# A change to a kernel

A Trainium2 kernel in raw Bass. Each change is traced through the code before it is run; then its result is given, and at the end why.

## The inputs

From the reference program:

~~~python
kernel_name = 'mk_gnn_preln_d2_gnn_r8_10aee3'
~~~

The reference program's inputs, by name, type and shape:

~~~text
x: float32 [6250, 160]
src: int32 [106250]
dst: int32 [106250]
edge_attr_4: float32 [106250, 4]
edge_attr_64: float32 [106250, 64]
node_vec1: float32 [6250, 1]
L0_gnn_lin1_ws: float32 [64, 64]
L0_gnn_lin1_wv: float32 [32, 32]
L0_gnn_fc_w1: float32 [64, 64]
L0_gnn_fc_w2: float32 [64, 224]
L0_gnn_sc_ws: float32 [64, 96]
L0_gnn_sc_wv: float32 [32, 32]
L0_gnn_lin2_ws: float32 [96, 96]
L0_gnn_lin2_wv: float32 [128, 32]
L1_gnn_Wm_ss: float32 [64, 64]
L1_gnn_Wm_vv: float32 [32, 64]
L1_gnn_Wm_sv: float32 [64, 32]
L1_gnn_Wm_vs: float32 [32, 32]
L1_gnn_Lm_s: float32 [64, 64]
L1_gnn_Lm_v: float32 [32, 32]
L1_gnn_Wu_ss: float32 [64, 64, 64]
L1_gnn_Wu_vv: float32 [32, 32, 64]
L1_gnn_Wu_sv: float32 [64, 32, 32]
L1_gnn_Wu_vs: float32 [32, 64, 32]
L1_gnn_Lu_s: float32 [64, 64]
L1_gnn_Lu_v: float32 [32, 32]
~~~

## The kernel

This version passes the check below. Parts that the changes do not touch are left out, as marked.

~~~python
from contextlib import ExitStack
import concourse.bass as bass
from concourse import mybir
F32 = mybir.dt.float32
BF16 = mybir.dt.bfloat16
I32 = mybir.dt.int32
ALU = mybir.AluOpType
ACT = mybir.ActivationFunctionType
AX = mybir.AxisListType
ds = bass.ds
TE = 125
S, V = 64, 32
C = S + 3 * V
W5 = 2 * S + 3 * V
MSG = 2 * S + 9 * V
PRE = S + V + 3 * V
G = 5
BT = 2 * G
PAIRS = BT // 2
WIN = 16
GWIN = 64
MAPS = 5
MSG_BANKS = 5
TABLES = G
CB = 5
HIDA, HIDB = 3 * TE, 2 * TE
NC = 2 * TE
# ... lines 28 to 32 left out
def spread(ap, axis, n):
    ap = ap.unsqueeze(axis)
    shape = list(ap.shape)
    shape[axis] = n
    return ap.to_broadcast(shape)
def others(i):
    return (i + 1) % 3, (i + 2) % 3
class Chain:
    def __init__(self, engine, sem, base=0):
        self.engine, self.sem, self.base, self.n = engine, sem, base, 0
    def step(self, ins):
        self.n += 1
        ins.then_inc(self.sem, 1)
    def wait(self):
        self.engine.wait_ge(self.sem, self.base + self.n)
def build(nc, a):
# ... lines 49 to 56 left out
    d = dict(
        table0=dram("table0", [N, C]), own0=dram("own0", [N, PRE]),
        h1=dram("h1_d", [N, C]), kept1=dram("kept1", [N, C]), scalars1_t=dram("scalars1_t", [S, N]),
        maps1=dram("maps1", [N + WIN, MAPS, C]), sums1=[dram(f"sums1_{k}", [SR, C]) for k in range(TABLES)],
# ... lines 61 to 64 left out
    with ExitStack() as top:
        def sb(ctx, name, shape, dt=F32):
            return ctx.enter_context(nc.sbuf_tensor(name, shape, dt))
        def ps(ctx, name, shape, dt=F32):
# ... lines 69 to 82 left out
        with ExitStack() as edges:
# ... lines 84 to 99 left out
            with ExitStack() as layer:
                b = dict(
                    es=sb(layer, "es", [128, HIDA + HIDB]), hid=sb(layer, "hid", [128, HIDA + HIDB]),
                    fc1=sb(layer, "fc1", [128, 128]), fc2=sb(layer, "fc2", [128, 2, W5]),
                    w_s=sb(layer, "w_s", [128, S + V]), w_v=sb(layer, "w_v", [128, V]),
# ... lines 105 to 117 left out
            with ExitStack() as layer:
                b = dict(
                    src_rows=sb(layer, "src_rows", [TE, 2, G, TE], I32), same=sb(layer, "same", [TE, 2, G, TE]),
                    earlier=sb(layer, "earlier", [TE, G, TE]), before=sb(layer, "before", [TE, TE]),
# ... lines 122 to 133 left out
def setup_stage(nc, a, d, e, sems, ident, ident_b, n_pass, N, T, passes_max):
    q = sems("setup_", "iotas rows loaded chain found worst stored back")
    PG = T // BT
    with ExitStack() as ctx:
# ... lines 138 to 144 left out
        with nc.Block() as block:
# ... lines 146 to 175 left out
            def _(dve):
# ... lines 177 to 188 left out
                dve.tensor_reduce(lo[:, :, :], by_group, AX.X, ALU.min)
                chain.step(dve.tensor_reduce(hi[:, :, :], by_group, AX.X, ALU.max))
                chain.wait()
                chain.step(dve.tensor_reduce(glo[:, :], lo[:, :, :], AX.X, ALU.min))
                chain.wait()
                dve.tensor_tensor(misfit[0:PG, 0, :, :], hi[:, :, :], lo[:, :, :], ALU.subtract)
                chain.step(dve.tensor_tensor(off[:, :, :], lo[:, :, :], spread(glo[:, :], 2, G), ALU.subtract))
# ... lines 196 to 199 left out
                dve.tensor_reduce(worst[:, :], misfit[:, :, :, :].rearrange("p m h t -> p (m h t)"), AX.X, ALU.max) \
                    .then_inc(q["worst"], 1)
                dve.wait_ge(q["worst"], 2)
                dve.tensor_scalar(fits[:, :], worst_all[:, :], -1.0, 1.0, ALU.mult, ALU.add)
                chain.step(dve.tensor_scalar(passes_f[:, :], worst_all[0:1, :], float(passes_max - 1), 1.0,
                                             ALU.mult, ALU.add))
# ... lines 206 to 210 left out
def normalise(dve, chain, act_sem, sqrt_sem, n_act, x_in, t, x_s, x_v, h):
    chain.wait()
    chain.step(dve.tensor_reduce(t["mean"][:, :], x_in, AX.X, ALU.add))
    chain.wait()
    chain.step(dve.tensor_scalar(t["mean"][:, :], t["mean"][:, :], -1.0 / C, None, ALU.mult))
    chain.wait()
    chain.step(dve.tensor_tensor(t["centred"][:, :, :], x_in, spread(t["mean"][:, :], 2, C), ALU.add))
    chain.wait()
    chain.step(dve.tensor_tensor(t["square"][:, :, :], t["centred"][:, :, :], t["centred"][:, :, :], ALU.mult))
    chain.wait()
    chain.step(dve.tensor_reduce(t["var"][:, :], t["square"][:, :, :], AX.X, ALU.add))
    chain.wait()
    dve.tensor_scalar(t["var"][:, :], t["var"][:, :], 1.0 / C, EPS, ALU.mult, ALU.add).then_inc(act_sem, 1)
# ... lines 224 to 226 left out
    dve.tensor_tensor(h[:, :, 0:S], x_s, spread(t["inv"][:, :], 2, S), ALU.mult)
    return dve.tensor_tensor(h[:, :, S:C].rearrange("p b (i c) -> p b i c", i=3), x_v,
                             spread(spread(t["inv"][:, :], 2, 3), 3, V), ALU.mult)
# ... lines 230 to 233 left out
def project_stage(nc, a, d, sb_in, ps_in, sems, ident, N):
    q = sems("proj_", "loaded0 loaded1 weights chain var std normed h turned h_t mm out_a out_v stored0 stored1")
    BODY_BLOCKS = 2 * CB
    BODIES = N // (TE * BODY_BLOCKS)
    with ExitStack() as ctx:
# ... lines 239 to 250 left out
        turned = ps_in(ctx, "turned", [128, 2, 4, TE + 3])
        out_s, out_v = ps_in(ctx, "proj_s", [128, 2, 512]), ps_in(ctx, "proj_v", [128, 2, 512])
        x_dram, table_dram, own_dram = node_blocks(a["x"]), node_blocks(d["table0"]), node_blocks(d["own0"])
        loaded, stored = [q["loaded0"], q["loaded1"]], [q["stored0"], q["stored1"]]
        with nc.Block() as block:
# ... lines 256 to 282 left out
            def _(dve):
                dve.wait_ge(q["weights"], 48)
                dve.tensor_scalar(node_s[:, :], node_w[:, :], S ** -0.5, None, ALU.mult)
                dve.tensor_scalar(node_v[:, :], node_w[:, :], V ** -0.5, None, ALU.mult).then_inc(q["weights"], 1)
                dve.wait_ge(q["weights"], 49)
                with dve.Fori(0, BODIES) as i:
# ... lines 289 to 296 left out
                    for j in range(BODY_BLOCKS):
# ... lines 298 to 300 left out
                        dve.wait_ge(q["mm"], k + 1)
                        scale = node_v[:, ds(k, 1)]
                        dve.tensor_scalar(gather_rows[:, par, b, S:C], out_v[0:TE, j % 2, 0:96], scale, None, ALU.mult)
                        dve.tensor_scalar(own_rows[:, par, b, 96:192], out_v[0:TE, j % 2, 96:192], scale, None,
                                          ALU.mult).then_inc(q["out_v"], 1)
            @block.scalar
            def _(act):
                act.wait_ge(q["weights"], 49)
                with act.Fori(0, BODIES) as i:
# ... lines 310 to 315 left out
                    for j in range(BODY_BLOCKS):
                        par, b, k = j // CB, j % CB, BODY_BLOCKS * i + j
                        act.wait_ge(q["turned"], k + 1)
                        act.activation(h_t[0:S, j % 2, 0, :], turned[0:S, j % 2, 0, 0:TE], ACT.Copy)
                        act.activation(h_t[:, j % 2, 1, :], turned[0:96, j % 2, 1, 0:TE], ACT.Copy).then_inc(q["h_t"], 1)
                        if b == 0:
                            act.wait_ge(stored[par], 32 * i)
                        act.wait_ge(q["mm"], k + 1)
                        scale = node_s[:, ds(k, 1)]
                        act.activation(gather_rows[:, par, b, 0:S], out_s[0:TE, j % 2, 0:S], ACT.Copy, scale=scale)
                        act.activation(own_rows[:, par, b, 0:96], out_s[0:TE, j % 2, S:160], ACT.Copy, scale=scale) \
                            .then_inc(q["out_a"], 1)
            @block.tensor
            def _(pe):
                pe.wait_ge(q["weights"], 48)
                with pe.Fori(0, BODIES) as i:
                    for j in range(BODY_BLOCKS):
# ... lines 333 to 346 left out
                        pe.matmul(out_v[0:TE, j % 2, 0:192], h_t[:, j % 2, 1, :], w_v[:, :], start=True, stop=True) \
                            .then_inc(q["mm"], 1)
# ... lines 349 to 362 left out
def set_windows(dve, chain, s, e, NG):
    base = e["pass_base"]
    chain.step(dve.tensor_scalar(base[:, :], base[:, :], float(WIN), None, ALU.add))
    chain.wait()
    dve.tensor_scalar(e["tile_off_i"][:, :], e["tile_off"][:, :], e["fast"][0:1, :], None, ALU.mult)
    chain.step(dve.tensor_scalar(e["dst_rel"][:, :], e["tile_min"][:, :], base[0:TE, :], e["fast"][0:TE, :],
                                 ALU.subtract, ALU.mult))
    chain.step(dve.tensor_scalar(e["group_min_now"][:, :], e["group_min"][:, :], base[0:1, :], e["fast"][0:1, :],
                                 ALU.subtract, ALU.mult))
    chain.wait()
    dve.memset(e["group_base_i"][:, 0:1], 0)
    dve.tensor_scalar(e["group_base_i"][:, 1:NG + 1], e["group_min_now"][:, :], base[0:1, :], None, ALU.add)
# ... lines 375 to 377 left out
def pack_offsets(dve, chain, e, NG):
# ... lines 379 to 381 left out
    chain.step(dve.scalar_tensor_tensor(low, off[:, :, 1], 64.0, off[:, :, 0], ALU.mult, ALU.add))
    chain.step(dve.scalar_tensor_tensor(high, off[:, :, 4], 64.0, off[:, :, 3], ALU.mult, ALU.add))
    chain.wait()
    chain.step(dve.scalar_tensor_tensor(low, off[:, :, 2], 64.0 ** 2, low, ALU.mult, ALU.add))
    chain.step(dve.tensor_scalar(high, high, 64.0 ** 3, None, ALU.mult))
    chain.wait()
    chain.step(dve.tensor_tensor(e["packed_off"][:, :], low, high, ALU.bitwise_or))
def make_onehots(dve, chain, s, used, e, hot, i, g):
    now = ds(BT * i + G * g, G)
    dve.wait_ge(used, BT * i + G * g + G)
    chain.step(dve.tensor_tensor(hot[:, g, :, 0, :], spread(e["slots"][:, :], 1, G),
                                 spread(e["dst_rel"][:, now], 2, WIN), ALU.is_equal))
    chain.wait()
    dve.tensor_tensor(hot[:, g, :, 1:5, :], spread(hot[:, g, :, 0, :], 2, 4),
                      spread(e["attr"][:, now, :], 3, WIN), ALU.mult).then_inc(s["onehots"], 1)
def layer0_start(nc, a, d, sems, b, e):
    q = sems("w0_", "loaded scaled")
    cleared = sems("clear_", "cleared")["cleared"]
    with nc.Block() as block:
# ... lines 401 to 407 left out
        def _(act):
            for table in d["sums1"]:
                act.dma_start(table.rearrange("(p r) f -> p (r f)", p=128).rearrange("p (r f) -> p r f", r=8),
                              spread(e["zeros"][:, :], 1, 8)).then_inc(cleared, 16)
            N = d["h1"].shape[0]
            act.dma_start(d["maps1"][N:N + WIN, :, :], spread(e["zeros"][0:WIN, 0:C], 1, MAPS)).then_inc(cleared, 16)
            act.wait_ge(cleared, 16 * TABLES + 16)
# ... lines 415 to 419 left out
        def _(dve):
# ... lines 421 to 426 left out
            dve.tensor_scalar(b["w_s"][0:V, :], b["w_s"][0:V, :], K_S0 * 3 ** -0.5, None, ALU.mult)
            dve.tensor_scalar(b["w_s"][S:128, :], b["w_s"][S:128, :], K_S0, None, ALU.mult)
            dve.tensor_scalar(b["w_v"][0:96, :], b["w_v"][0:96, :], K_V0, None, ALU.mult)
            dve.tensor_scalar(b["w_v"][96:128, :], b["w_v"][96:128, :], K_V0 * 2 ** -0.5, None, ALU.mult)
def layer0_pass(nc, a, d, s, e, b, T):
# ... lines 432 to 435 left out
    OUT_S, OUT_V = HIDA + 9, HIDA + 9 + GWIN
    part_cols = [(0, 2 * S)] + [(2 * S + 3 * V * i, 3 * V) for i in range(3)]
    with nc.Block() as block:
# ... lines 439 to 458 left out
        def _(dve):
            chain = Chain(dve, s["based"])
            dve.sem_inc(s["products"], BT)
            dve.sem_inc(s["scattered"], BT)
# ... lines 463 to 468 left out
            def products(i, p):
# ... lines 470 to 474 left out
                dve.tensor_tensor(msg[:, two, 0:2 * S].rearrange("p t (w c) -> p t w c", w=2),
                                  w[0:TE, p % 3, :, 0:2 * S].rearrange("p t (w c) -> p t w c", w=2),
                                  spread(gathered[:, two, 0:S], 2, 2), ALU.mult)
                for t in range(2):
                    dve.tensor_tensor(
                        msg[:, 2 * p + t, 2 * S:MSG].rearrange("p (i w c) -> p i w c", i=3, w=3),
                        spread(w[0:TE, p % 3, t, 2 * S:W5].rearrange("p (w c) -> p w c", w=3), 1, 3),
                        spread(gathered[:, 2 * p + t, S:C].rearrange("p (i c) -> p i c", i=3), 2, 3),
                        ALU.mult).then_inc(s["products"], 1)
            def fold_group(count, par, ch):
                dve.wait_ge(s["evacuated"], count + 1)
                src = b["cross_in"]
                ch.step(dve.tensor_tensor(b["sum_s"][0:V, par, :], src[0:V, par, 0, 0, :], src[0:V, par, 1, 1, :],
                                          ALU.add))
                for c in range(3):
                    j, k = others(c)
                    dve.tensor_tensor(b["sum_v"][96:128, par, c, :], src[V:2 * V, par, j, k, :],
                                      src[V:2 * V, par, k, j, :], ALU.subtract)
                ch.wait()
                dve.tensor_tensor(b["sum_s"][0:V, par, :], b["sum_s"][0:V, par, :], src[0:V, par, 2, 2, :],
                                  ALU.add).then_inc(s["folded"], 1)
            def add_group(count):
# ... lines 497 to 500 left out
                dve.tensor_tensor(window, window, hm[0:96, OUT_S:OUT_S + 2 * GWIN].rearrange("p (k n) -> p k n", k=2),
                                  ALU.add).then_inc(s["added"], 1)
# ... lines 503 to 526 left out
        def _(act):
            act.sem_inc(s["evacuated"], 1)
# ... lines 529 to 534 left out
            def evacuate(i, g):
                act.wait_ge(s["scattered"], BT * i + G * g + G + BT)
                act.wait_ge(s["mapped"], 2 * i + g)
                act.activation(b["sum_v"][0:S, g, :, :], acc[0:S, g, 0, 1:4, :], ACT.Copy)
                act.activation(b["sum_s"][S:128, g, :], acc[S:128, g, 0, 0, :], ACT.Copy)
                act.activation(b["sum_v"][S:96, g, :, :], acc[S:96, g, 1:4, 0, :], ACT.Copy)
                act.activation(b["cross_in"][:, g, :, :, :], acc[0:64, g, 1:4, 1:4, :], ACT.Copy) \
# ... lines 542 to 549 left out
        def _(pe):
# ... lines 551 to 562 left out
            def begin_group(i, g):
                pe.wait_ge(s["evacuated"], 2 * i + g)
                for half in range(2):
                    pe.matmul(acc[:, g, 2 * half:2 * half + 2, :, :].rearrange("p c k n -> p (c k n)"),
# ... lines 567 to 571 left out
            def scatter(i, t, off):
                g, k = t // G, t % G
                pe.wait_ge(s["products"], BT * i + t + 1 + BT)
                for c, (col, m) in enumerate(part_cols):
                    mm = pe.matmul(acc[0:m, g, c, :, ds(off, WIN)], msg[:, t, col:col + m], hot[:, g, k, 1:5, :],
                                   start=False, stop=(k == G - 1), skip_group_check=True)
                mm.then_inc(s["scattered"], 1)
            def map_group(count, par, hid_act):
# ... lines 580 to 582 left out
                for c in range(3):
                    mm = pe.matmul(hm[V * c:V * c + V, OUT_V:OUT_V + GWIN], b["w_v"][:, :], b["sum_v"][:, par, c, :],
                                   start=True, stop=True)
                mm.then_inc(s["mapped"], 1)
# ... lines 587 to 626 left out
                dve.tensor_scalar(b["before"][:, :], order[:, :], 0.0, None, ALU.is_gt)
                dve.tensor_copy(b["spare"][:, :], number[:, :])
def layer1_pass(nc, a, d, s, e, b, T, N):
# ... lines 630 to 635 left out
    with nc.Block() as block:
# ... lines 637 to 664 left out
        def _(dve):
            chain = Chain(dve, s["based"])
            dve.sem_inc(s["turned"], BT)
            dve.sem_inc(s["idx_set"], 2)
            set_windows(dve, chain, s, e, T // G)
            chain.wait()
            with dve.Fori(0, BODIES) as i:
                ch = Chain(dve, s["chain"], 10 * i)
                for g in range(2):
# ... lines 674 to 676 left out
                    ch.step(dve.tensor_tensor(same[:, g, :, :], b["src_rows"][:, g, :, :], spread(src, 2, TE),
# ... lines 678 to 680 left out
                    ch.step(dve.tensor_tensor(b["earlier"][:, :, :], same[:, g, :, :], spread(b["before"][:, :], 1, G),
                                              ALU.mult))
                    ch.wait()
                    ch.step(dve.tensor_reduce(b["double"][:, :], b["earlier"][:, :, :], AX.X, ALU.max))
                    ch.wait()
                    ch.step(dve.scalar_tensor_tensor(b["shift"][:, :], src, b["spare"][:, :], b["double"][:, :],
                                                     ALU.subtract, ALU.mult))
# ... lines 688 to 693 left out
        def _(pe):
# ... lines 695 to 707 left out
            pe.sem_inc(s["msg_mm"], BT)
# ... lines 709 to 715 left out
        def _(act):
            def turned_rows(i, t):
                act.wait_ge(s["turned"], BT * i + t + 1 + BT)
                act.wait_ge(s["msg_mm"], BT * i + t - 1 + BT)
                act.activation(turned[:, t % 2, :], turned_ps[0:rows, t % 2, 0:TE], ACT.Copy) \
                    .then_inc(s["turned_out"], 1)
            def message_rows(i, t):
                act.wait_ge(s["msg_mm"], BT * i + t + 1 + BT)
                act.wait_ge(s["gathered"][t], 16 * i)
                act.activation(msg[:, t, :], msg_ps[0:TE, t % MSG_BANKS, 0:C], ACT.Copy).then_inc(s["msg_out"], 1)
            act.sem_inc(s["turned_out"], 2)
            act.sem_inc(s["msg_out"], MSG_BANKS)
# ... lines 728 to 734 left out
        def _(pool):
            for i in range(BODIES):
                for t in range(BT):
# ... lines 738 to 741 left out
                    if t >= TABLES:
                        pool.wait_ge(s["gathered"][t - TABLES], 16 * i + 16)
                    elif i > 0:
                        pool.wait_ge(s["gathered"][t + TABLES], 16 * i)
                    pool.indirect_dma_start(d["sums1"][t % TABLES][:, :],
                                            bass.IndirectOffsetOnAxis(ap=e["idx_now"][:, g, k:k + 1], axis=0),
                                            msg[:, t, :], None, compute_op=ALU.add) \
                        .then_inc(s["gathered"][t], 16)
            end_of_pool_dmas(pool, s, T)
def middle_stage(nc, a, d, sb_in, ps_in, sems, ident, ident_b, agg_t, N):
    q = sems("mid_", "mark loaded0 loaded1 weights chain copied back pre sig gated var std normed h casts rests kept turned "
                     "h_t lin added turned_b parts stored0 stored1 mapped maps_stored0 maps_stored1")
# ... lines 754 to 756 left out
    with ExitStack() as ctx:
# ... lines 758 to 765 left out
        parts = sb_in(ctx, "parts", [TE, 2, CB, 5, 3, V], BF16)
# ... lines 767 to 770 left out
        back, turned = ps_in(ctx, "back", [128, 512]), ps_in(ctx, "turned1", [128, 2, 4, TE + 3])
        lin_a, lin_b = ps_in(ctx, "lin_a", [128, 2, 512]), ps_in(ctx, "lin_b", [128, 2, 512])
        turned_b = ps_in(ctx, "turned_b", [128, 8, TE + 3], BF16)
        maps_stored = [q["maps_stored0"], q["maps_stored1"]]
        loaded, stored = [q["loaded0"], q["loaded1"]], [q["stored0"], q["stored1"]]
        def chunk_of(ap, k):
            return node_blocks(ap)[:, ds(k, 1), :, :].rearrange("p k b f -> p (k b) f")
        with nc.Block() as block:
# ... lines 779 to 806 left out
            def _(pool):
                with pool.Fori(0, BODIES) as i:
                    for par in range(2):
                        pool.wait_ge(q["back"], BODY_BLOCKS * i)
                        pool.sem_inc(q["mark"], 1)
                        pool.tensor_copy(agg_c[:, par, :, :], agg_t[:, :, ds((2 * i + par) * CN, CN)]) \
                            .then_inc(q["copied"], 1)
                    for par in range(2):
# ... lines 815 to 817 left out
                        pool.sem_inc(q["mark"], 1)
                        pool.tensor_tensor(kept[:, par, :, :], x1[:, par, :, :], h[:, par, :, :], ALU.add) \
                            .then_inc(q["kept"], 1)
                        by_part = parts[:, par, :, :, :, :].rearrange("p b g a c -> p (b g) a c")
                        h_g = h[:, par, :, :].rearrange("p b (g c) -> p (b g) c", c=V)
                        rest_g = rest[:, :, :].rearrange("p b (g c) -> p (b g) c", c=V)
                        for n in range(2):
                            pool.wait_ge(q["casts"], 3 * c + n + 1)
                            pool.wait_ge(q["rests"], 2 * c + n)
                            pool.sem_inc(q["mark"], 1)
# ... lines 828 to 830 left out
            def _(dve):
                dve.wait_ge(q["weights"], 48)
                dve.memset(maps[:, :, :], 0.0)
                dve.tensor_scalar(m_s[:, :], m_s[:, :], INV8, None, ALU.mult)
                dve.tensor_scalar(m_v[:, 0:192], m_v[:, 0:192], INV_SQRT32 * INV_SQRT3, None, ALU.mult)
                dve.tensor_scalar(m_v[:, 192:480], m_v[:, 192:480], INV_SQRT32, None, ALU.mult).then_inc(q["gated"], 1)
                with dve.Fori(0, BODIES) as i:
                    chain = Chain(dve, q["chain"], 16 * i)
                    for par in range(2):
# ... lines 840 to 842 left out
                        for j in range(CB):
                            k = BODY_BLOCKS * i + CB * par + j
                            dve.wait_ge(q["back"], k + 1)
                            dve.scalar_tensor_tensor(pre[:, j, :], back[0:TE, 0:PRE],
                                                     node_w[:, ds(k, 1)], own[:, par, j, :], ALU.mult, ALU.add) \
# ... lines 848 to 851 left out
                        vec = pre[:, :, 96:PRE].rearrange("p b (i c) -> p b i c", i=3)
                        dve.tensor_tensor(pre[:, :, 0:S], pre[:, :, 0:S], sig[:, :, 0:S], ALU.mult)
                        chain.step(dve.tensor_tensor(vec, vec, spread(sig[:, :, S:96], 2, 3), ALU.mult))
                        chain.wait()
                        dve.tensor_tensor(x1[:, par, :, 0:S], x[:, par, :, 0:S], pre[:, :, 0:S], ALU.add)
                        chain.step(dve.tensor_tensor(
                            x1[:, par, :, S:C].rearrange("p b (i c) -> p b i c", i=3), by_component(x[:, par, :, S:C]),
                            vec, ALU.add))
# ... lines 860 to 865 left out
                    for j in range(BODY_BLOCKS):
# ... lines 867 to 874 left out
                        dve.tensor_tensor(kept[:, par, b, :], kept[:, par, b, :], lin_b[0:TE, j % 2, 192:352], ALU.add)
# ... lines 876 to 880 left out
            def _(act):
                def turned_features(i, j):
# ... lines 883 to 885 left out
                    act.activation(hs_t[:, par, TE * b:TE * b + TE], turned[0:S, j % 2, 0, 0:TE], ACT.Copy)
                    act.activation(hv_t[:, j % 2, :], turned[0:96, j % 2, 1, 0:TE], ACT.Copy).then_inc(q["h_t"], 1)
                with act.Fori(0, BODIES) as i:
                    for par in range(2):
# ... lines 890 to 902 left out
                        h_g = h[:, par, :, :].rearrange("p b (g c) -> p (b g) c", c=V)
                        rest_g = rest[:, :, :].rearrange("p b (g c) -> p (b g) c", c=V)
                        for n in range(3):
                            act.wait_ge(q["rests"], 2 * c + n)
                            act.activation(by_part[:, :, n, :], h_g if n == 0 else rest_g, ACT.Copy) \
                            .then_inc(q["casts"], 1)
                    turned_features(i, 0)
                    for j in range(BODY_BLOCKS):
# ... lines 911 to 917 left out
                        act.activation(by_map[:, 0:5:4, 0:S], lin[:, 0:2 * S].rearrange("p (k f) -> p k f", k=2), ACT.Copy)
                        act.activation(maps[:, j % 2, C + S:C + S + 3 * (C + V)]
                                       .rearrange("p (k f) -> p k f", f=C + V)[:, :, 0:V],
                                       spread(lin[:, 2 * S:2 * S + V], 1, 3), ACT.Copy)
                        act.activation(by_map[:, 1:4, 0:S], lin[:, 160:352].rearrange("p (k f) -> p k f", k=3), ACT.Copy) \
                            .then_inc(q["mapped"], 1)
                        act.wait_ge(q["mapped"], k + 1)
                        act.wait_ge(q["added"], k + 1)
                        act.dma_start(d["maps1"][ds(k * TE, TE), :, :].rearrange("p k f -> p (k f)"), maps[:, j % 2, :]) \
                            .then_inc(maps_stored[j % 2], 16)
                for par in range(2):
                    act.wait_ge(maps_stored[par], 16 * CB * BODIES)
            @block.tensor
            def _(pe):
                pe.wait_ge(q["gated"], 1)
                def transposes(i, j):
                    par, b, k = j // CB, j % CB, BODY_BLOCKS * i + j
                    if b == 0:
                        pe.wait_ge(q["casts"], 3 * (2 * i + par) + 3)
                    pe.transpose(turned[0:96, j % 2, 1, 0:TE], h[:, par, b, S:C], ident[0:TE, 0:TE])
                    pe.transpose(turned[0:S, j % 2, 0, 0:TE], h[:, par, b, 0:S], ident[0:TE, 0:TE]) \
                        .then_inc(q["turned"], 1)
                    pe.wait_ge(q["parts"], k)
                    for g in range(5):
                        mm = pe.transpose(turned_b[0:96, g, 0:TE],
                                          parts[:, par, b, g, :, :].rearrange("p a c -> p (a c)"),
                                          ident_b[0:TE, 0:TE])
                    mm.then_inc(q["turned_b"], 1)
                def products(i, j):
                    par, b, k = j // CB, j % CB, BODY_BLOCKS * i + j
                    pe.wait_ge(q["h_t"], k + 1)
                    pe.wait_ge(q["added"], k - 1 if j >= 2 else BODY_BLOCKS * i)
                    pe.wait_ge(q["mapped"], k - 1 if j >= 2 else BODY_BLOCKS * i)
                    hs, hv = hs_t[:, par, TE * b:TE * b + TE], hv_t[:, j % 2, :]
                    for out, left, right in (
                            (lin_a[0:TE, j % 2, 0:160], hs, m_s[:, 0:160]),
                            (lin_b[0:TE, j % 2, 192:256], hs, m_s[:, 160:224]),
                            (lin_a[0:TE, j % 2, 160:352], hv, m_v[:, 0:192]),
                            (lin_b[0:TE, j % 2, 0:192], hv, m_v[:, 192:384]),
                            (lin_b[0:TE, j % 2, 256:352], hv, m_v[:, 384:480])):
                        mm = pe.matmul(out, left, right, start=True, stop=True)
                    mm.then_inc(q["lin"], 1)
                with pe.Fori(0, BODIES) as i:
                    for j in range(BODY_BLOCKS):
                        par, b, k = j // CB, j % CB, BODY_BLOCKS * i + j
                        if b == 0:
                            pe.wait_ge(q["copied"], 2 * i + par + 1)
                        pe.wait_ge(q["pre"], k)
                        for part in range(2):
                            mm = pe.transpose(back[0:TE, 96 * part:96 * part + 96],
                                              agg_c[:, par, part, TE * b:TE * b + TE], ident[0:96, 0:96])
                        mm.then_inc(q["back"], 1)
                    transposes(i, 0)
                    for j in range(BODY_BLOCKS):
                        if j + 1 < BODY_BLOCKS:
                            transposes(i, j + 1)
# ... lines 974 to 984 stand in the diff
        sel_i = sb_in(ctx, "sel_i", [96, 16 * 128], I32)
        sel_s, sel_v = sb_in(ctx, "sel_s", [96, 16, 128], BF16), sb_in(ctx, "sel_v", [96, 8, 128], BF16)
        parts = sb_in(ctx, "parts_in", [96, 2, 5, NC], BF16)
        h_node, kept = sb_in(ctx, "h_node", [TE, 2, 2, C]), sb_in(ctx, "kept_in", [TE, 2, 2, C])
        hs_t = sb_in(ctx, "hs_t_in", [S, 2, NC])
        a_s = sb_in(ctx, "a_s", [128, 2, NC])
        a_v = sb_in(ctx, "a_v", [128, 2, 3, NC])
        sums = sb_in(ctx, "sums_in", [TE, 2, TABLES, 2, C])
# ... lines 993 to 1002 stand in the diff
        LOADS = 16 * (4 + TABLES)
        def turn(c, par):
            return c // 2
        def rows(ap, c):
            return ap.rearrange("(k b p) f -> p k b f", b=2, p=TE)[:, ds(c, 1), :, :] \
                .rearrange("p k b f -> p (k b) f")
        def chunks(engine, body):
            for c in range(CHUNKS):
                body(c, c % 2, (c + 1, (c + 1) % 2) if c + 1 < CHUNKS else None)
        def source(o):
            if o < SS_OPS:
                plane, first = o // 8, 2 * (o % 8)
                return plane, sel_s, first, None, w_ss, 2 * o
            i, first = divmod(o - SS_OPS, 4)
            return 2 + i, sel_v, 2 * first, i, w_vv, 2 * first
        with nc.Block() as block:
            @block.sync
            def _(sp):
                sp.dma_start(w_ss[:, :, :], a["wu_ss"].rearrange("(c j) v w -> (j v) c w", j=2)).then_inc(q["weights"], 16)
                sp.dma_start(w_vv[:, :, :], a["wu_vv"].rearrange("(c j) v w -> (j v) c w", j=4)).then_inc(q["weights"], 16)
                sp.dma_start(w_sv[:, :], a["wu_sv"]).then_inc(q["weights"], 16)
                sp.dma_start(w_vs[S:2 * S, :], a["wu_vs"]).then_inc(q["weights"], 16)
                def load(c, par):
                    sp.dma_start(parts[:, par, :, :], d["parts_t"][:, :, ds(c * NC, NC)]).then_inc(loaded[par], 16)
                    sp.dma_start(h_node[:, par, :, :], rows(d["h1"], c)).then_inc(loaded[par], 16)
                    for k in range(TABLES):
                        sp.dma_start(sums[:, par, k, :, :], rows(d["sums1"][k][0:N, :], c)).then_inc(loaded[par], 16)
                    sp.dma_start(kept[:, par, :, :], rows(d["kept1"], c)).then_inc(loaded[par], 16)
                    sp.dma_start(hs_t[:, par, :], d["scalars1_t"][:, ds(c * NC, NC)]).then_inc(loaded[par], 16)
                def store(c, par):
                    sp.wait_ge(q["out"], c + 1)
                    sp.dma_start(rows(a["out"], c), result[:, par, :, :]).then_inc(stored[par], 16)
                load(0, 0)
                load(1, 1)
                for c in range(CHUNKS):
                    store(c, c % 2)
                    if c + 2 < CHUNKS:
                        load(c + 2, c % 2)
                sp.wait_ge(stored[0], 16 * (CHUNKS - CHUNKS // 2))
                sp.wait_ge(stored[1], 16 * (CHUNKS // 2))
            @block.gpsimd
            def _(pool):
                for part in range(3):
                    pool.iota(sel_i[V * part:V * part + V, :], [[-2, 16], [-1, 2], [0, 64]], base=0,
                              channel_multiplier=1).then_inc(q["iotas"], 1)
                pool.wait_ge(q["scaled"], 1)
                for part in range(3):
# ... lines 1050 to 1062 stand in the diff
                        pool.wait_ge(q["chain"], (TABLES - 1) * c + k - 1)
# ... lines 1064 to 1079 stand in the diff
                    for blk in range(2):
                        last = act.activation(
# ... lines 1082 to 1087 stand in the diff
                    act.wait_ge(q["turned"], 2 * c + 2)
# ... lines 1089 to 1112 stand in the diff
                        pe.wait_ge(q["a_wide"], c + 1)
                    pe.wait_ge(q["a_t"], 2 * c + pair)
                    for k in range(2):
                        for blk in range(2):
                            first = 128 * (2 * pair + k)
                            mm = pe.transpose(turned[:, NC * k + TE * blk:NC * k + TE * blk + TE],
                                              a_wide[:, par, blk, first:first + 128], ident[0:TE, 0:TE])
                    mm.then_inc(q["turned"], 1)
                def copy_rows(c, par, o):
                    plane, sel, first, _, _, _ = source(o)
                    if OPS * c + o >= 2:
                        pe.wait_ge(q["prod"], OPS * c + o - 1)
                    for t in range(2):
                        mm = pe.matmul(rep[:, o % 2, NC * t:NC * t + NC], sel[:, first + t, :], parts[:, par, plane, :],
                                       start=True, stop=True)
                    mm.then_inc(q["rep"], 1)
                def contract(c, o):
                    _, _, _, _, weight, first = source(o)
                    if o == 0:
                        pe.wait_ge(q["summed"], c)
                    pe.wait_ge(q["prod"], OPS * c + o + 1)
                    for t in range(2):
                        for blk in range(2):
                            mm = pe.matmul(total[0:TE, S * blk:S * blk + S],
                                           prod[:, (OPS * c + o) % 3, t, TE * blk:TE * blk + TE], weight[:, first + t, :],
                                           start=(o == 0 and t == 0 and blk == 0), stop=(o == OPS - 1 and t == 1),
                                           skip_group_check=True)
                    mm.then_inc(q["pair_done"], 1)
                def chunk(c, par, following):
                    for o in range(OPS):
                        contract(c, o)
                        if o + 2 < OPS:
                            copy_rows(c, par, o + 2)
                        elif following:
                            copy_rows(*following, o + 2 - OPS)
                        if o in (11, 13):
                            matrices(c, par, 1, (o - 11) // 2)
                        if following:
                            if o in (16, 18):
                                turn_sums(*following, (o - 16) // 2)
                            if o == OPS - 4:
                                pe.wait_ge(q["a_t"], 2 * c + 3)
                            if o in (OPS - 4, OPS - 2):
                                matrices(*following, 0, (o - OPS + 4) // 2)
                for pair in range(2):
                    turn_sums(0, 0, pair)
                pe.wait_ge(q["a_t"], 1)
                for piece in range(2):
                    matrices(0, 0, 0, piece)
                copy_rows(0, 0, 0)
                copy_rows(0, 0, 1)
                chunks(pe, chunk)
            @block.vector
            def _(dve):
                dve.wait_ge(q["iotas"], 3)
                dve.tensor_scalar(sel_s[:, :, :].rearrange("p c n -> p (c n)"), sel_i[:, :], 0.0, None, ALU.is_equal) \
                    .then_inc(q["scaled"], 1)
                dve.wait_ge(q["iotas"], 6)
                dve.tensor_scalar(sel_v[:, :, :].rearrange("p c n -> p (c n)"), sel_i[:, 0:8 * 128], 0.0, None,
                                  ALU.is_equal).then_inc(q["scaled"], 1)
                dve.wait_ge(q["weights"], 64)
                for w, k in ((w_ss[:, :, :], INV64), (w_vv[:, :, :], INV_SQRT3 * INV32),
                             (w_sv[:, :], INV_SQRT2048), (w_vs[S:2 * S, :], INV_SQRT2048)):
                    dve.tensor_scalar(w, w, k, None, ALU.mult).then_inc(q["scaled"], 1)
# ... lines 1177 to 1192 stand in the diff
                    dve.wait_ge(q["rep"], OPS * c + o + 1)
                    if OPS * c + o >= 3:
                        dve.wait_ge(q["pair_done"], OPS * c + o - 2)
                    other = a_s[:, par, :] if i is None else a_v[:, par, i, :]
                    dve.tensor_tensor(prod[:, (OPS * c + o) % 3, :, :], rep[:, o % 2, 0:2 * NC].rearrange("p (t n) -> p t n", t=2),
                                      spread(other, 1, 2), ALU.mult).then_inc(q["prod"], 1)
                def close(c, par):
                    dve.wait_ge(q["pair_done"], OPS * (c + 1))
                    dve.wait_ge(stored[par], 16 * turn(c, par))
# ... lines 1202 to 1208 stand in the diff
                        .then_inc(q["out"], 1)
                def begin(c, par):
                    dve.wait_ge(loaded[par], LOADS * turn(c, par) + LOADS)
                    dve.wait_ge(q["a_t"], 2 * c + 2)
                    product(c, par, 0)
                def chunk(c, par, following):
                    for o in range(OPS):
                        if o > 0:
                            product(c, par, o)
                        for blk in range(2):
                            if o in TERMS_AT[blk]:
                                vector_terms(c, par, blk, TERMS_AT[blk].index(o))
                            if o in REDUCE_AT[blk]:
                                reduce(c, blk, REDUCE_AT[blk].index(o))
                    if following:
# ... lines 1224 to 1230 stand in the diff
    import concourse.bacc as bacc
    from concourse.bass_utils import run_bass_kernel_spmd
    arrays = layout({k: np.asarray(v) for k, v in inputs.items()})
    nc = bacc.Bacc("TRN2", target_bir_lowering=False, num_devices=1)
    aps = {}
    for name, value in arrays.items():
        aps[name] = nc.dram_tensor("in_" + name, value.shape, mybir.dt.from_np(value.dtype), kind="ExternalInput").ap()
    aps["out"] = nc.dram_tensor("out", arrays["x"].shape, F32, kind="ExternalOutput").ap()
    build(nc, aps)
    r = run_bass_kernel_spmd(nc, [{"in_" + k: v for k, v in arrays.items()}], core_ids=[0])
    return r.results[0]["out"]
def layout(g):
    import numpy as np
    E, N = g["src"].shape[0], g["x"].shape[0]
    T = E // TE
    def f(shape):
        return np.zeros(shape, np.float32)
    def diagonal(*blocks):
        k, m = blocks[0].shape
        out = f((3 * k, 3 * m * len(blocks)))
        for n, w in enumerate(blocks):
            for i in range(3):
                out[k * i:k * i + k, m * (3 * n + i):m * (3 * n + i) + m] = w
        return out
    edge_t = f((128, (T // BT + 1) * (BT // 2) * TE))
    edge_t[:, :T // 2 * TE] = g["edge_attr_64"].reshape(T // 2, 2, TE, S).transpose(1, 3, 0, 2).reshape(2 * S, -1)
    fc1 = f((128, 128))
    fc1[:S, :S] = fc1[S:, S:] = g["L0_gnn_fc_w1"]
    w1, w2, w3, w4, w5 = np.split(g["L0_gnn_fc_w2"], [64, 128, 160, 192], axis=1)
    fc2 = f((128, 2, W5))
    fc2[:S, 0] = fc2[S:, 1] = np.concatenate([w2, w1, w4, w5, w3], axis=1)
    lin2_s = f((128, 96))
    lin2_s[:V], lin2_s[S:] = g["L0_gnn_lin2_ws"][S:], g["L0_gnn_lin2_ws"][:S]
    arrays = {
        "x": g["x"],
        "src_t": g["src"].reshape(T, TE).T, "dst_t": g["dst"].reshape(T, TE).T, "dst": g["dst"], "src": g["src"],
        "attr_t": g["edge_attr_4"].reshape(T, TE, 4).transpose(1, 0, 2),
        "edge_t": edge_t,
        "node_t": g["node_vec1"].reshape(N // TE, TE).T,
        "lin_s": np.concatenate([g["L0_gnn_lin1_ws"], g["L0_gnn_sc_ws"]], axis=1),
        "lin_v": diagonal(g["L0_gnn_lin1_wv"], g["L0_gnn_sc_wv"]),
        "fc1": fc1, "fc2": fc2,
        "lin2_s": lin2_s, "lin2_v": g["L0_gnn_lin2_wv"],
        "m_s": np.concatenate([g["L1_gnn_Lm_s"], g["L1_gnn_Wm_ss"], g["L1_gnn_Wm_sv"], g["L1_gnn_Lu_s"]], axis=1),
        "m_v": np.concatenate([diagonal(g["L1_gnn_Wm_vv"]),
                               diagonal(g["L1_gnn_Lm_v"], g["L1_gnn_Wm_vs"], g["L1_gnn_Lu_v"])], axis=1),
        "wu_ss": g["L1_gnn_Wu_ss"], "wu_vv": g["L1_gnn_Wu_vv"],
        "wu_sv": g["L1_gnn_Wu_sv"].transpose(0, 2, 1).reshape(S, V * V),
        "wu_vs": g["L1_gnn_Wu_vs"].transpose(1, 2, 0).reshape(S, V * V),
    }
    return {k: np.ascontiguousarray(v) for k, v in arrays.items()}
~~~

## The check

Each version is built for the chip and then run in the instruction-level simulator with its race detector on. The run must end, and the outputs must be finite and agree with the reference within bounds. A version can fail by a data race, a semaphore race, a deadlock, NaN or inf, wrong values, a read of memory that it has not written, or a refusal by the build. The simulator fills memory that was never written with NaN and refuses most reads of bytes that still belong to an earlier tile.

## Change 1, to the kernel above

~~~diff
--- before.py
+++ after.py
@@ -974,11 +974,12 @@
                         products(i, j)
 def update_stage(nc, a, d, sb_in, ps_in, sems, zeros_b, ident, N):
     q = sems("upd_", "loaded0 loaded1 weights iotas scaled chain a_wide turned a_t m rep prod "
-                     "pair_done terms halved reduced summed out stored0 stored1")
+                     "pair_done terms m_copied terms2 halved quartered reduced summed out stored0 stored1")
     CHUNKS, PAIR = N // NC, 2 * NC
     SS_OPS, VV_OPS = 16, 12
     OPS = SS_OPS + VV_OPS
-    TERMS_AT, REDUCE_AT = ((0, 2, 4, 6, 8, 10), (16, 17, 19, 20, 22, 23)), ((7, 11, 14), (21, 25, 27))
+    TERMS_AT, REDUCE_AT = ((0, 2, 4, 6), (14, 16, 18, 20)), ((8, 11, 15), (21, 24, 27))
+    POOL_ORDER = (2, 0, 1)
     with ExitStack() as ctx:
         w_ss, w_vv = sb_in(ctx, "w_ss", [128, 32, S]), sb_in(ctx, "w_vv", [128, 8, S])
         w_sv, w_vs = sb_in(ctx, "w_sv", [S, V * V]), sb_in(ctx, "w_vs", [2 * S, V * V])
@@ -993,10 +994,12 @@
         a_wide = sb_in(ctx, "a_wide", [TE, 2, 2, 2 * S + 12 * V])
         prod = sb_in(ctx, "prod", [128, 3, 2, NC])
         terms = sb_in(ctx, "terms", [TE, 3, V, 2, V])
-        half = sb_in(ctx, "half", [TE, 3 * V, V])
+        m_sb = sb_in(ctx, "m_sb", [TE, 2, 2, V * V])
+        half = sb_in(ctx, "half", [TE, V, V])
+        quarter = sb_in(ctx, "quarter", [TE, 3, V, V // 2])
         vec = sb_in(ctx, "vec", [TE, 2, 96])
         result = sb_in(ctx, "result", [TE, 2, 2, C])
-        m_ps = ps_in(ctx, "m_ps", [128, 2, V * V])
+        m_ps = ps_in(ctx, "m_ps", [128, 2, 2, 512])
         rep = ps_in(ctx, "rep", [128, 2, 512])
         total, turned = ps_in(ctx, "total", [128, 512]), ps_in(ctx, "turned2", [128, 512])
         loaded, stored = [q["loaded0"], q["loaded1"]], [q["stored0"], q["stored1"]]
@@ -1050,13 +1053,27 @@
                     pool.iota(sel_i[V * part:V * part + V, 0:8 * 128], [[-4, 8], [-1, 4], [0, 32]], base=0,
                               channel_multiplier=1).then_inc(q["iotas"], 1)
                 pool.wait_ge(q["iotas"], 6)
-                def halve(c, blk):
-                    for i in range(3):
-                        n = 6 * c + 3 * blk + i
-                        pool.wait_ge(q["terms"], n + 1)
-                        pool.wait_ge(q["reduced"], n + 1)
-                        pool.tensor_tensor(half[:, V * i:V * i + V, :], terms[:, i, :, 0, :], terms[:, i, :, 1, :],
-                                           ALU.add).then_inc(q["halved"], 1)
+                def terms_here(c, par, blk):
+                    pool.wait_ge(q["m_copied"], 4 * c + 2 * blk + 2)
+                    pool.wait_ge(q["chain"], (TABLES - 1) * (c + 1))
+                    pool.wait_ge(q["halved"], 6 * c + 3 * blk)
+                    for n in range(2):
+                        source_i = (sums[:, par, 0] if n == 0 else h_node[:, par])[:, blk, S + 2 * V:S + 3 * V]
+                        pool.tensor_tensor(terms[:, 2, :, n, :], m_sb[:, blk, n, :].rearrange("p (w v) -> p w v", v=V),
+                                           spread(source_i, 1, V), ALU.mult).then_inc(q["terms2"], 1)
+                def halve(c, blk, pos):
+                    i, n = POOL_ORDER[pos], 6 * c + 3 * blk + pos
+                    if i == 2:
+                        pool.wait_ge(q["terms2"], 4 * c + 2 * blk + 2)
+                    else:
+                        pool.wait_ge(q["terms"], 4 * c + 2 * blk + i + 1)
+                    pool.wait_ge(q["quartered"], n)
+                    pool.tensor_tensor(half[:, :, :], terms[:, i, :, 0, :], terms[:, i, :, 1, :], ALU.add) \
+                        .then_inc(q["halved"], 1)
+                    pool.wait_ge(q["halved"], n + 1)
+                    pool.wait_ge(q["reduced"], n - 2 if n >= 2 else 0)
+                    pool.tensor_tensor(quarter[:, i, :, :], half[:, :, 0:V // 2], half[:, :, V // 2:V], ALU.add) \
+                        .then_inc(q["quartered"], 1)
                 def add_tables(c, par):
                     pool.wait_ge(loaded[par], LOADS * turn(c, par) + LOADS)
                     for k in range(1, TABLES):
@@ -1064,16 +1081,30 @@
                         pool.tensor_tensor(sums[:, par, 0, :, :], sums[:, par, 0, :, :], sums[:, par, k, :, :], ALU.add) \
                             .then_inc(q["chain"], 1)
                 def chunk(c, par, following):
-                    halve(c, 0)
+                    terms_here(c, par, 0)
+                    halve(c, 0, 0)
+                    halve(c, 0, 1)
                     if following:
                         add_tables(*following)
-                    halve(c, 1)
-                pool.sem_inc(q["halved"], 3)
+                    halve(c, 0, 2)
+                    terms_here(c, par, 1)
+                    for pos in range(3):
+                        halve(c, 1, pos)
                 add_tables(0, 0)
                 chunks(pool, chunk)
             @block.scalar
             def _(act):
-                def copies(c, par):
+                def copy_matrices(c, blk):
+                    earlier = 2 * c + blk - 1
+                    if earlier > 0:
+                        act.wait_ge(q["terms"], 2 * earlier)
+                        act.wait_ge(q["terms2"], 2 * earlier)
+                    for piece in range(2):
+                        f = 512 * piece
+                        act.wait_ge(q["m"], 4 * c + 2 * blk + piece + 1)
+                        act.activation(m_sb[:, blk, :, f:f + 512], m_ps[0:TE, piece, :, :], ACT.Copy) \
+                            .then_inc(q["m_copied"], 1)
+                def widen(c, par):
                     act.wait_ge(q["chain"], (TABLES - 1) * (c + 1))
                     act.activation(a_wide[:, par, :, 0:2 * S].rearrange("p b (r f) -> p b r f", r=2),
                                    spread(sums[:, par, 0, :, 0:S], 2, 2), ACT.Copy)
@@ -1082,6 +1113,7 @@
                             a_wide[:, par, blk, 2 * S:].rearrange("p (i r f) -> p i r f", i=3, r=4),
                             spread(sums[:, par, 0, blk, S:C].rearrange("p (i f) -> p i f", i=3), 2, 4), ACT.Copy)
                     last.then_inc(q["a_wide"], 1)
+                def copies(c, par):
                     act.wait_ge(q["turned"], 2 * c + 1)
                     act.activation(a_s[:, par, :], turned[:, 0:NC], ACT.Copy)
                     act.activation(a_v[:, par, 0, :], turned[:, NC:2 * NC], ACT.Copy).then_inc(q["a_t"], 1)
@@ -1089,24 +1121,28 @@
                     act.activation(a_v[:, par, 1:3, :], turned[:, 0:2 * NC].rearrange("p (k n) -> p k n", k=2),
                                    ACT.Copy).then_inc(q["a_t"], 1)
                 def chunk(c, par, following):
+                    copy_matrices(c, 0)
                     if following:
                         act.wait_ge(q["out"], c)
+                        widen(*following)
+                    copy_matrices(c, 1)
+                    if following:
                         copies(*following)
+                widen(0, 0)
                 copies(0, 0)
                 chunks(act, chunk)
             @block.tensor
             def _(pe):
                 pe.wait_ge(q["scaled"], 6)
                 def matrices(c, par, blk, piece):
-                    if piece == 0:
-                        pe.wait_ge(q["terms"], 6 * c + 3 * blk)
+                    if c + blk > 0:
+                        pe.wait_ge(q["m_copied"], 4 * c + 2 * blk + piece - 1)
                     f = 512 * piece
                     for n, left, right in ((0, hs_t[:, par], w_sv[:, f:f + 512]),
                                            (1, a_s[S:2 * S, par], w_vs[S:2 * S, f:f + 512])):
-                        mm = pe.matmul(m_ps[0:TE, n, f:f + 512], left[:, TE * blk:TE * blk + TE], right,
+                        mm = pe.matmul(m_ps[0:TE, piece, n, :], left[:, TE * blk:TE * blk + TE], right,
                                        start=True, stop=True)
-                    if piece == 1:
-                        mm.then_inc(q["m"], 1)
+                    mm.then_inc(q["m"], 1)
                 def turn_sums(c, par, pair):
                     if pair == 0:
                         pe.wait_ge(loaded[par], LOADS * turn(c, par) + LOADS)
@@ -1177,16 +1213,17 @@
                 def vector_terms(c, par, blk, piece):
                     i, n = divmod(piece, 2)
                     if piece == 0:
-                        dve.wait_ge(q["m"], 2 * c + blk + 1)
-                    dve.wait_ge(q["halved"], 6 * c + 3 * blk + i + 1)
+                        dve.wait_ge(q["m_copied"], 4 * c + 2 * blk + 2)
+                    dve.wait_ge(q["halved"], max(6 * c + 3 * blk + i - 1, 0))
                     source_i = (sums[:, par, 0] if n == 0 else h_node[:, par])[:, blk, S + V * i:S + V * i + V]
-                    ins = dve.tensor_tensor(terms[:, i, :, n, :], m_ps[0:TE, n, :].rearrange("p (w v) -> p w v", v=V),
+                    ins = dve.tensor_tensor(terms[:, i, :, n, :], m_sb[:, blk, n, :].rearrange("p (w v) -> p w v", v=V),
                                             spread(source_i, 1, V), ALU.mult)
                     if n == 1:
                         ins.then_inc(q["terms"], 1)
-                def reduce(c, blk, i):
-                    dve.wait_ge(q["halved"], 6 * c + 3 * blk + i + 4)
-                    dve.tensor_reduce(vec[:, blk, V * i:V * i + V], half[:, V * i:V * i + V, :], AX.X, ALU.add) \
+                def reduce(c, blk, pos):
+                    i, n = POOL_ORDER[pos], 6 * c + 3 * blk + pos
+                    dve.wait_ge(q["quartered"], n + 1)
+                    dve.tensor_reduce(vec[:, blk, V * i:V * i + V], quarter[:, i, :, :], AX.X, ALU.add) \
                         .then_inc(q["reduced"], 1)
                 def product(c, par, o):
                     i = source(o)[3]
@@ -1202,7 +1239,7 @@
                     dve.tensor_tensor(result[:, par, :, 0:S], kept[:, par, :, 0:S],
                                       total[0:TE, 0:2 * S].rearrange("p (b f) -> p b f", b=2), ALU.add) \
                         .then_inc(q["summed"], 1)
-                    dve.wait_ge(q["reduced"], 6 * c + 9)
+                    dve.wait_ge(q["reduced"], 6 * c + 6)
                     dve.tensor_tensor(by_component(result[:, par, :, S:C]),
                                       kept[:, par, :, S:C].rearrange("p b (i c) -> p b i c", i=3),
                                       vec[:, :, :].rearrange("p b (i c) -> p b i c", i=3), ALU.add) \
@@ -1224,7 +1261,6 @@
                         begin(*following)
                     close(c, par)
                 begin(0, 0)
-                dve.sem_inc(q["reduced"], 3)
                 chunks(dve, chunk)
 def kernel(**inputs):
     import numpy as np
~~~

### Trace

1. Hunks, in order.
 - Semaphore list: adds `m_copied`, `terms2`, `quartered`. `TERMS_AT` becomes four pieces per block, `REDUCE_AT` moves, and `POOL_ORDER = (2, 0, 1)` is new.
 - Buffers: `m_sb` is new, `half` shrinks to one slot, `quarter` is new, and `m_ps` is reshaped to [128, 2, 2, 512].
 - Pool: `terms_here` and a two-step `halve` are added, and the `halved` preload of 3 is removed.
 - ACT: `copy_matrices` is added, and `widen` is split from `copies`.
 - PE: `matrices` waits on `m_copied`, and `m` is incremented per piece.
 - DVE: `vector_terms` reads `m_sb`, `reduce` reads `quarter`, `close` waits 6c+6, and the `reduced` preload of 3 is removed.

2. Space. `m_ps` is 4 banks before and after. With `rep` 2, `total` 1 and `turned2` 1, that makes 8. Each `m_ps[.., piece, n, :]` is 512 fp32, exactly one bank. In SBUF per partition, `m_sb` adds 16384 B, `quarter` adds 6144 B and `half` goes from 12288 to 4096 B, so growth is 14336 B. The stage's printed tensors sum to 134408 B, against about 208 KiB usable. The outer tensors are in left-out lines, but there are about 78000 B for them.

3. Operands. In `terms_here` and `halve` Pool touches only `m_sb`, `sums`, `h_node`, `terms`, `half` and `quarter`, all SBUF, so the GpSimd PSUM ban stated in the Trainium skill's page "PSUM — Partial Sum Buffer" is kept. Shapes: `terms[:, 2, :, n, :]` is [125,32,32], the `m_sb` view is [125,32,32], and the spread source is [125,32,32]. `quarter[:, i]` is [125,32,16], reduced along X to 32 columns of `vec`. The ACT copy is [125,2,512] on both sides.

4. Does the new layout keep values? PE writes piece p, matrix n, columns 512p onward of the weight. ACT puts them at `m_sb[blk, n, 512p:]`. The whole row then equals the old `m_ps[n]`. `terms` covers i=0,1 by DVE (`divmod(piece, 2)`, pieces 0..3) and i=2 by Pool, with source S+2V:S+3V, matching S+V*i. The sums over n, then over the two v halves, then over 16 give the full sum up to rounding.

5. Let g = 2c+blk. Is `m_ps` overwritten too early? PE at (g, piece) waits `m_copied` ≥ 2g+piece-1. The copy of (g-1, piece) is number 2(g-1)+piece+1 = 2g+piece-1, an exact match. For g=1, piece 0 the value is 1, and for g=0 no earlier reader exists. ACT waits `m` ≥ 2g+piece+1, raised on the second matmul of the piece; TensorE matmuls complete in program order. ACT and PE therefore never hold the same piece's banks together.

6. Is `m_sb[:, blk]` overwritten under a reader? The earlier user is g-2. ACT has `earlier = g-1` and waits `terms` ≥ 2(g-1) and `terms2` ≥ 2(g-1), which are all increments of groups 0..g-2. For g=1, `earlier` is 0 and slot 1 is fresh. For g=2 the values are 2 and 2, covering group 0. The DVE n=0 reads have no increment, but each precedes an n=1 piece on the strict-FIFO VectorE queue, whose completion is counted.

7. `terms` slots. DVE waits `halved` ≥ 3g+i-1. The previous reader for i=0 is pos 1 of g-1, completion 3(g-1)+2 = 3g-1. For i=1 it is pos 2, completion 3g. Both match; at g=0 the values clamp to 0. Pool's i=2 write waits `halved` ≥ 3g, more than needed. For the reads, i=2 waits `terms2` ≥ 2g+2, and i=0,1 wait `terms` ≥ 2g+i+1. These match increments of two per group.

8. `half` and `quarter`. Writing `half` waits `quartered` ≥ n, so every earlier read of it is complete. The second add waits `halved` ≥ n+1. Is `quarter[i]` still being reduced? The same i was used at n-3, whose reduce is number n-2, and the wait is n-2. At n=3 that is 1, which is pos 0 of group 0. DVE reads after `quartered` ≥ n+1. With the preload gone, `reduced` reaches 6c+6 at the end of chunk c, as `close` asks.

9. Do Pool's new reads of `sums` and `h_node` have writers ordered before them? `terms_here` waits `chain` ≥ 4(c+1), exactly the adds through chunk c, and `add_tables(c)` waited for the full `loaded[par]`. Could the next load overwrite them? Load c+2 follows `store(c)`, which waits `out` ≥ c+1. That follows all six reduces, hence all quarters, halves and `terms2` of chunk c. PE's reads of `hs_t` are covered through `m` and `m_copied`.

10. The ACT split. `widen(c+1)` keeps both `out` ≥ c and the `chain` wait. The last reader of that `a_wide` slot was `turn_sums(c-1)`, which precedes the contractions that `out` ≥ c implies. `copies(c+1)` follows the same `out` wait, and its slot of `a_s` was last read by the chunk c-1 products and by `matrices(c-1, 1)`, already consumed.

11. Deadlock, first chunk. Pool runs `add_tables(0)`, ACT `widen(0)`, PE `turn_sums` pair 0, ACT first copy, PE pair 1, ACT second copy. PE then does both pieces of g=0; ACT copies them, so `m_copied`=2. DVE at o=0 passes 2 and by o=2 sets `terms`=1. Pool does `terms2`=2, halve n=0, then n=1 on `terms`≥1, then `add_tables(1)`. This feeds `widen(1)`, after which ACT can reach `copy_matrices(0,1)`. PE at o=11 waits `m_copied` ≥1 and at o=13 ≥2, so g=1 is produced. DVE at o=14 needs `m_copied` 4 and `halved` 2. PE's contraction 13 needs only product 13, already issued, so no cycle forms. Reduces at o=8, 11, 15 need `quartered` 1, 2, 3; the third needs `terms` 2, set at o=6.

12. Second half of the chunk. Reduces at o=21, 24, 27 need `quartered` 4, 5, 6. Number 5 needs `terms` 3 (o=16), and number 6 needs `terms` 4 (o=20). All precede the DVE waits. PE at o=16 waits `a_wide` ≥2, from `widen(1)`, and `copies(1)` behind `copy_matrices(0,1)` feeds the `a_t` ≥3 wait at o=18 and 24. At o=24 and 26 PE waits `m_copied` 3 and 4, available.

13. Middle chunk c=3. `add_tables(4)` waits a load behind `out` ≥3, made by `close(2)` before DVE's chunk 3 body. `copy_matrices(3,0)` has `earlier`=5 and waits `terms` and `terms2` ≥10, set by groups 0..4. `matrices(4,0,0)` waits `m_copied` ≥15, which `copy_matrices(3,1)` gives. In the last chunk `following` is None: ACT still copies both groups, Pool skips only the table add, and DVE closes.

14. Weighing. Each removed wait has a counterpart, and each semaphore has one producing engine. The riskiest new access is ACT's overwrite of `m_sb` under two readers, closed by the paired `terms` and `terms2` waits at `2 * earlier`. What remains open is only the left-out allocation lines. The forecast is that the version builds, runs to the end and agrees.

Verdict before the run: it passes the check (chance of passing: 91 in 100).

### Result

The version passed the check. It also gave the right result on a Trainium2 chip.

## Why change 1 passed

A near version failed with a data race:

~~~text
PsumBankConflict: PSUM bank conflict (core 0): DVE READ(m_ps) and the earlier Activation READ(m_ps) both use PSUM bank 0, partitions 0-31, and nothing orders them: the earlier instruction is Activation instruction #3144 and engine DVE is only synchronized with Activation instructions through #3143.
Prior Instruction I-13819 : ACT Activation wait:S[upd_terms2]>=0 out=[dt.float32@m_sb_set:[[2048, 125], [1, 2048]]] in=[dt.float32@m_ps_set:[[2048, 125], [1, 2048]], 0, 1, 0] func=ActivationFunctionType.Copy  update:S[upd_m_copied]++1
[cut]
~~~

From that version to this one (the hunks that bear on the fault; 2 others are left out):

~~~diff
--- before.py
+++ after.py
@@ -1096,7 +1096,13 @@
             def _(act):
                 def copy_matrices(c, blk):
-                    act.wait_ge(q["m"], 2 * c + blk + 1)
-                    act.wait_ge(q["terms2"], 4 * c + 2 * blk)
-                    act.activation(m_sb[:, :, :], m_ps[0:TE, :, :], ACT.Copy).then_inc(q["m_copied"], 1)
+                    earlier = 2 * c + blk - 1
+                    if earlier > 0:
+                        act.wait_ge(q["terms"], 2 * earlier)
+                        act.wait_ge(q["terms2"], 2 * earlier)
+                    for piece in range(2):
+                        f = 512 * piece
+                        act.wait_ge(q["m"], 4 * c + 2 * blk + piece + 1)
+                        act.activation(m_sb[:, blk, :, f:f + 512], m_ps[0:TE, piece, :, :], ACT.Copy) \
+                            .then_inc(q["m_copied"], 1)
                 def widen(c, par):
                     act.wait_ge(q["chain"], (TABLES - 1) * (c + 1))
@@ -1130,14 +1136,12 @@
                 pe.wait_ge(q["scaled"], 6)
                 def matrices(c, par, blk, piece):
-                    if piece == 0:
-                        pe.wait_ge(q["terms"], 4 * c + 2 * blk)
-                        pe.wait_ge(q["m_copied"], 2 * c + blk)
+                    if c + blk > 0:
+                        pe.wait_ge(q["m_copied"], 4 * c + 2 * blk + piece - 1)
                     f = 512 * piece
                     for n, left, right in ((0, hs_t[:, par], w_sv[:, f:f + 512]),
                                            (1, a_s[S:2 * S, par], w_vs[S:2 * S, f:f + 512])):
-                        mm = pe.matmul(m_ps[0:TE, n, f:f + 512], left[:, TE * blk:TE * blk + TE], right,
+                        mm = pe.matmul(m_ps[0:TE, piece, n, :], left[:, TE * blk:TE * blk + TE], right,
                                        start=True, stop=True)
-                    if piece == 1:
-                        mm.then_inc(q["m"], 1)
+                    mm.then_inc(q["m"], 1)
                 def turn_sums(c, par, pair):
                     if pair == 0:
@@ -1210,8 +1214,8 @@
                     i, n = divmod(piece, 2)
                     if piece == 0:
-                        dve.wait_ge(q["m"], 2 * c + blk + 1)
+                        dve.wait_ge(q["m_copied"], 4 * c + 2 * blk + 2)
                     dve.wait_ge(q["halved"], max(6 * c + 3 * blk + i - 1, 0))
                     source_i = (sums[:, par, 0] if n == 0 else h_node[:, par])[:, blk, S + V * i:S + V * i + V]
-                    ins = dve.tensor_tensor(terms[:, i, :, n, :], m_ps[0:TE, n, :].rearrange("p (w v) -> p w v", v=V),
+                    ins = dve.tensor_tensor(terms[:, i, :, n, :], m_sb[:, blk, n, :].rearrange("p (w v) -> p w v", v=V),
                                             spread(source_i, 1, V), ALU.mult)
                     if n == 1:
~~~

The easiest place to break is the set of PSUM banks behind `m_ps`, because ACT now evacuates them and DVE needs the values of the same group. In the near version both engines started on `m`: ACT copied `m_ps[0:TE, :, :]`, and DVE's `vector_terms` read `m_ps[0:TE, n, :]` behind `dve.wait_ge(q["m"], 2 * c + blk + 1)`. Nothing ordered the two reads. The message names that pair on bank 0: a DVE read against ACT's I-13819, whose wait `upd_terms2>=0` fits group 0.

In this version `vector_terms` reads `m_sb[:, blk, n, :]` behind `dve.wait_ge(q["m_copied"], 4 * c + 2 * blk + 2)`. ACT is therefore the only reader of `m_ps`. PE's refill of a piece waits `4 * c + 2 * blk + piece - 1`, exactly the previous group's copy of that piece.

The deciding rule comes from the message and from the PSUM skill page, which agree: two engines on one bank and quadrant must be ordered, and two reads also collide. The page reports measured errors and wrong data for ScalarE and VectorE reads together. In the earlier passing kernel DVE alone read `m_ps`, and PE waited on `terms`.

The trace in hindsight. The forecast was right. Steps 5 and 6 decided it: PE's wait of 2g+piece-1 equals the previous copy of that piece, and the waits at `2 * earlier` cover both readers of `m_sb`. Step 5 paired only ACT with PE; the pair that broke the near version, DVE with ACT, was never raised, though step 1 notes that `vector_terms` reads `m_sb`. Step 2 rested on left-out allocations: 134408 B recounts correctly, and the pass settles that the outer tensors fit. The reported correct chip run also supports this version on hardware.

To carry over. When a change adds a second engine that reads a PSUM tile, list every reader of each bank as well as the writer, and check that a semaphore orders the readers or that the other reader now takes the SBUF copy.
